# A change to a kernel

A Trainium2 kernel in raw Bass. Each change is traced through the code before it is run; then its result is given, and at the end why.

## The inputs

The reference program's inputs, by name, type and shape:

~~~text
L0_attn_x: float32 [2, 512, 256]
L0_attn_w_qkv: float32 [256, 768]
L0_attn_w_out: float32 [256, 256]
L0_attn_q_gamma: float32 [16]
L0_attn_k_gamma: float32 [16]
L0_ffn_w_gate: float32 [256, 1024]
L0_ffn_w_up: float32 [256, 1024]
L0_ffn_w_down: float32 [1024, 256]
L0_c: float32 [2, 256]
L0_wmod: float32 [256, 1536]
L1_attn_in_proj_w: float32 [512, 256]
L1_attn_gate_proj_w: float32 [512, 256]
L1_attn_out_proj_w: float32 [256, 512]
L1_attn_conv_weight: float32 [512, 4]
L1_attn_conv_bias: float32 [512]
L1_attn_dt_w: float32 [8, 64]
L1_attn_dt_b: float32 [8]
L1_attn_A_log: float32 [8, 64]
L1_attn_B: float32 [8, 64]
L1_attn_C: float32 [8, 64]
L1_attn_D: float32 [8, 64]
L1_ffn_W1: float32 [1024, 256]
L1_ffn_W2: float32 [256, 1024]
L1_ffn_W3: float32 [1024, 256]
L1_c: float32 [2, 256]
L1_wmod: float32 [256, 1536]
~~~

## The kernel

This version passes the check below. Parts that the changes do not touch are left out, as marked.

~~~python
from contextlib import ExitStack
import numpy as np
import concourse.bass as bass
from concourse import mybir
F32 = mybir.dt.float32
R32 = mybir.dt.float32r
I32 = mybir.dt.int32
BF16 = mybir.dt.bfloat16
ALU = mybir.AluOpType
ACT = mybir.ActivationFunctionType
AX = mybir.AxisListType
P = 128
NB, SEQ, D = 2, 512, 256
TT = SEQ // P
DC = D // P
NH, HD = 16, 16
HALF = HD // 2
HID = 1024
FC = HID // P
GB = FC // 4
INNER = 512
KC = INNER // P
SH, SHD = 8, 64
TAPS = 4
SLOT = 64
SHIFT = 3 * HD
HPG = 4
NG = NB * NH // HPG
GPB = NH // HPG
EARLY = 12
RING = 7
LN_EPS, RMS_EPS = 1e-5, 1e-6
RSQRT_GUESS = float(0x5F3759DF)
LOWEST = -3.0e38
NEG = -1.0e30
C_ID = 0
C_HAD = C_ID + P
C_MASK = C_HAD + P
C_COS = C_MASK + SEQ
C_SIN = C_COS + TT * HD
C_END = C_SIN + TT * HD
S_CONV, S_BIAS, S_ALOG, S_B, S_C, S_D, S_END = 0, 4, 5, 6, 7, 8, 9
def maxima_steps(g, lo, hi):
    return [("mx", g, n // TT, n % TT) for n in range(lo, hi)] if g < NG else []
def attention_steps(g):
    nxt = maxima_steps(g + 1, EARLY, HPG * TT)
    between = {1: [("pv", g - 1, 1), ("pv", g - 1, 2)] if g else [], 5: [("oN", g - 1)] if g else []}
    if g < 2:
        between[3] = [("qkv", 1, 2 * g)]
    if g == GPB + 1:
        between[3] = [("y", 0, 0, i) for i in range(TT // 2)]
    if g == NG - 2:
        between[7] = [("gu", 1, 0, 0), ("gu", 1, 0, 1)]
    scores = [("st", g, s, i) for s, n in ((0, 4), (1, 4), (2, 2)) for i in range(n)]
    steps = []
    for i, sc in enumerate(scores):
        steps += [sc] + nxt[i:i + 1] + between.get(i, [])
        if i == 7:
            if g < 2:
                steps.append(("qkv", 1, 2 * g + 1))
            if g != 2 and g + 2 < NG:
                steps.append(("T", g + 2))
        if i == 5 and g + 1 < NG:
            steps.append(("maxT", g + 1))
    if g == 2:
        steps.append(("T", g + 2))
    steps += [("pv", g, 0)] + maxima_steps(g + 2, 0, EARLY)
    if g == GPB:
        steps.append(("aT", 0))
    if g == GPB + 1:
        steps.append(("ln", 1, 0))
    return steps
def plan():
    def gu(n, b, lo, hi):
        return [("gu", n, b, f) for f in range(lo, hi)]
    def proj(b, lo, hi):
        return [("proj", b, k) for k in range(lo, hi)]
    def y(n, b):
        return [("y", n, b, i) for i in range(TT // 2)]
    s = [("ln", 0, 0), ("modT", 0, 0)] + [("qkv", 0, t) for t in range(TT)]
    s += [("modT", 0, 1), ("modT", 1, 0), ("modT", 1, 1), ("T", 0), ("gT", 0)]
    s += maxima_steps(0, 0, 16) + [("T", 1), ("maxT", 0), ("gT", 1)] + maxima_steps(1, 0, EARLY) + [("ln", 0, 1)]
    for g in range(NG):
        s += attention_steps(g)
    s += gu(1, 0, 2, 3) + [("pv", NG - 1, 1), ("pv", NG - 1, 2)] + gu(1, 0, 3, 4) + [("oN", NG - 1)] + gu(1, 0, 4, 5)
    s += [("aT", 1)] + y(0, 1) + gu(1, 0, 5, 7) + [("ln", 1, 1)] + gu(1, 0, 7, 8)
    s += gu(1, 1, 0, 5) + y(1, 0) + gu(1, 1, 5, 7) + [("ln", 2, 0)] + gu(1, 1, 7, 8)
    s += proj(0, 0, 4) + [("y", 1, 1, 0), ("dt", 0), ("y", 1, 1, 1), ("spread", 0)]
    s += [("y", 2, 0, 0), ("ln", 2, 1), ("y", 2, 0, 1)] + proj(1, 0, 2) + [("ln", 3, 0)] + proj(1, 2, 4)
    s += gu(3, 0, 0, 2) + [("dt", 1)] + gu(3, 0, 2, 3) + [("spread", 1), ("had",)] + gu(3, 0, 3, 8) + y(2, 1)
    s += [("y", 3, 0, 0), ("ln", 3, 1), ("y", 3, 0, 1)] + gu(3, 1, 0, 8) + y(3, 1)
    return s
def products(stage):
    k = stage[0]
    if k == "ln":
        return [("ln", stage[1], stage[2], c) for c in range(DC)]
    if k == "gT":
        return [("gT", stage[1], w) for w in range(2)]
    if k == "qkv":
        return [("qk",) + stage[1:], ("v",) + stage[1:]]
    if k == "T":
        return [(n, stage[1], j) for j in range(2) for n in ("qT", "kT")]
    if k in ("modT", "mx", "st", "maxT", "oN", "dt", "y"):
        return [stage]
    if k == "pv":
        return []
    if k == "aT":
        return [("aT", stage[1], c) for c in range(DC)]
    if k == "gu":
# ... lines 110 to 117 left out
def adaln_blocks(nc, x, wqkv, wout, gammas, wgu0, wdn0, wmod, cT, wproj, woutp, chan, dtw, dtb, wgu1, w2t, consts, spread_sel, out):
# ... lines 119 to 123 left out
    with ExitStack() as ctx:
        cursor = [(nc.sbuf_base + 31) // 32 * 32]
        def at(name, shape, dt=F32):
            n = int(np.prod(shape[1:])) * (2 if dt == BF16 else 4)
            t = nc.alloc_sbuf_tensor_at(name, shape, dt, offset=cursor[0])
            cursor[0] += (n + 31) // 32 * 32
            return t
# ... lines 131 to 140 left out
        silu_c = at("silu_c", [P, 2, DC, NB])
        modT = at("modT", [P, 2, 4, DC, NB])
        gates = at("gates", [P, 2, 2, NB, D])
        stats = at("stats", [P, TT, 6])
# ... lines 145 to 152 left out
        X = at("X", [P, NB * TT, D])
# ... lines 154 to 169 left out
        QT = at("QT", [P, 3, 2, SEQ], R32)
        KT = at("KT", [P, 3, 2, 2, SEQ], R32)
# ... lines 172 to 174 left out
        early = cursor[0]
        PTa = at("PTa", [P, HPG, SEQ])
        PTb = at("PTb", [P, HPG, SEQ])
        PTc = at("PTc", [P, HPG, SEQ // 2])
        oT = at("oT", [P, SEQ])
        junk = at("junk", [P, 2, SEQ], BF16)
        mx = at("mx", [P, 2, TT, HPG])
        negm = at("negm", [HPG, SEQ], R32)
        rc = at("rc", [P, TT, HPG])
        att_at = cursor[0]
        att = at("att", [P, TT, D])
# ... lines 186 to 189 left out
        sel_raw = nc.alloc_sbuf_tensor_at("sel_raw", [P, KC, P], F32, offset=aT_at)
        wq_raw = nc.alloc_sbuf_tensor_at("wq_raw", [P, DC, 3 * D], F32, offset=stage_at)
        cursor[0] = stage_at
        sq = at("sq", [P, TT, 2, NH, HD])
# ... lines 194 to 215 left out
        H = [H0, H1]
# ... lines 217 to 238 left out
        PT = [PTa, PTb, PTc]
        bank = [ctx.enter_context(nc.psum_tensor(f"bank{i}", [P, SEQ], F32)) for i in range(RING)]
        pv_bank = ctx.enter_context(nc.psum_tensor("pv_bank", [P, SEQ], F32))
        def sem(name):
            return ctx.enter_context(nc.semaphore(name))
        bank_full = [sem(f"bank_full{i}") for i in range(RING)]
        bank_free = [sem(f"bank_free{i}") for i in range(RING)]
        x_in = [sem(f"x_in{b}") for b in range(NB)]
        wq_in, cst_in, wout_in = sem("wq_in"), sem("cst_in"), sem("wout_in")
        ident_in = sem("ident_in")
        wmod_in = [sem(f"wmod_in{i}") for i in range(4)]
# ... lines 250 to 267 left out
            sem("decay_done"), sem("skip_done"), sem("y_done"), sem("comb_done"))
        w2_mixed = sem("w2_mixed")
        sel_done, rope_done = sem("sel_done"), sem("rope_done")
        def ps(u):
            return bank[place[u][0]]
        def claim(eng, u):
            if place[u][1]:
                eng.wait_ge(bank_free[place[u][0]], place[u][1])
        def filled(eng, u):
            eng.wait_ge(bank_full[place[u][0]], place[u][1] + 1)
        def read(eng, u):
            eng.wait_ge(bank_free[place[u][0]], place[u][1] + 1)
        def h_used(eng, n, b):
            filled(eng, (("v", b, TT - 1), ("up", 1, b, FC - 1), ("gt", b, KC - 1))[n])
        def fill(ins, u):
            ins.then_inc(bank_full[place[u][0]], 1)
        def free(ins, u):
            ins.then_inc(bank_free[place[u][0]], 1)
        block = ctx.enter_context(nc.Block())
        NCONST = 5
        @block.sync
        def _(sp):
            xv = x.rearrange("(b t p) d -> b p t d", b=NB, p=P)
            ov = out.rearrange("(b t p) d -> b p t d", b=NB, p=P)
            sp.dma_start(X[:, 0:TT, :], xv[0]).then_inc(x_in[0], 16)
            sp.dma_start(c_s[:], cT).then_inc(c_in, 16)
            sp.dma_start(cst[:, 0:P], consts[:, 0:P]).then_inc(ident_in, 16)
            sp.dma_start(wq_raw[:], wqkv).then_inc(wq_in, 16)
            def wmod_load(l, half):
                cols = slice(3 * D * half, 3 * D * (half + 1))
                sp.dma_start(wmod_s[:, l, :, cols], wmod[:, l, :, cols]).then_inc(wmod_in[2 * l + half], 16)
            wmod_load(0, 0)
            sp.dma_start(gam[:], gammas).then_inc(gam_in, 16)
            sp.dma_start(cst[:, P:], consts[:, P:]).then_inc(cst_in, 16)
            sp.dma_start(X[:, TT:2 * TT, :], xv[1]).then_inc(x_in[1], 16)
            wmod_load(0, 1)
            wmod_load(1, 0)
            wmod_load(1, 1)
            sp.dma_start(sel_raw[:], spread_sel).then_inc(sel_in, 16)
            sp.dma_start(ch[:], chan).then_inc(chan_in, 16)
            sp.dma_start(dtw_s[:], dtw).then_inc(chan_in, 16)
            sp.dma_start(dtb_s[:], dtb).then_inc(chan_in, 16)
            sp.dma_start(wout_s[:], wout).then_inc(wout_in, 16)
            def stage_load(i):
                src = wgu0[:, 2 * i:2 * i + 2] if i < 4 else wproj[:, 2 * (i - 4):2 * (i - 4) + 2] if i < 6 else wgu1[:, 2 * (i - 6):2 * (i - 6) + 2]
                if i >= 2:
                    sp.wait_ge(stage_split, i - 1)
                sp.dma_start(stage[:, i % 2], src).then_inc(stage_in[i % 2], 16)
            for g in range(NG):
                read(sp, ("maxT", g))
                for j in range(2):
                    sp.dma_start(QT[SHIFT:P:SLOT, g % 3, j, :].bitcast(F32), negm[2 * j:2 * j + 2, :].bitcast(F32)).then_inc(shift_in[g % 2], 16)
                if g == GPB:
                    sp.wait_ge(qk_split, NB * TT)
                    stage_load(0)
                    stage_load(1)
                if g >= NG - 2:
                    stage_load(g - NG + 4)
            filled(sp, ("st", NG - 1, 2, 1))
            sp.dma_start(wdn_s[:], wdn0).then_inc(wdn_in, 16)
            sp.dma_start(woutp_s[:], woutp).then_inc(woutp_in, 16)
            stage_load(4)
            stage_load(5)
            for i in range(6, 8):
                stage_load(i)
            sp.wait_ge(sparse_done, NB * GB)
            sp.dma_start(w2a[:], w2t).then_inc(w2_in, 16)
            for i in range(8, 10):
                stage_load(i)
            for b in range(NB):
                for i in range(TT // 2):
                    sp.wait_ge(x_done, 2 * (2 * 3 + b) + i + 1)
                    sp.dma_start(ov[b][:, 2 * i:2 * i + 2, :], X[:, TT * b + 2 * i:TT * b + 2 * i + 2, :]).then_inc(out_done, 16)
            sp.wait_ge(out_done, 16 * TT)
        @block.gpsimd
        def _(pool):
            g = nc.gpsimd
            chain = [0]
            def link(ins):
                chain[0] += 1
                ins.then_inc(pool_chain, 1)
                pool.wait_ge(pool_chain, chain[0])
            def rope(n):
                t = n % TT
                read(pool, ("qk", n // TT, t))
                if n == 0:
                    pool.wait_ge(rope_done, 1)
                else:
                    pool.wait_ge(roped, n)
                for lo, hi in ((0, HALF), (HALF, 0)):
# ... lines 358 to 362 left out
            def gate_columns(l):
                pool.wait_ge(gateT_done, 2 * l + 2)
                if l:
                    filled(pool, ("gT", l - 1, 1))
                g.tensor_copy(g_cols[:],
                              gateT[:, l].unsqueeze(4).broadcast_to([P, 2, DC, NB, P])).then_inc(g_cols_done, 1)
            def split_stage(i):
                half = stage[:, i % 2]
                if i < 4 or i >= 6:
                    j = i % 4 if i < 4 else i - 6
                    hi_t, lo_t = (gua_hi, gua_lo) if j < 2 else (gub_hi, gub_lo)
                    j = j % 2
                else:
                    hi_t, lo_t, j = pj_hi, pj_lo, i - 4
                pool.wait_ge(stage_in[i % 2], 16 * (i // 2 + 1))
                link(g.tensor_copy(hi_t[:, 2 * j:2 * j + 2], half))
                g.tensor_tensor(lo_t[:, 2 * j:2 * j + 2], half, hi_t[:, 2 * j:2 * j + 2].bitcast(F32), ALU.subtract).then_inc(stage_split, 1)
            def causal(gr, s, i):
                read(pool, ("st", gr, s, i))
                if s == 0:
                    v = PTa[:, i, 0:P].unsqueeze(1)
                elif s == 1:
                    v = PTb[:, i, :].rearrange("p (c k) -> p c k", k=P)[:, 0:4:3, :]
                else:
                    v = PTc[:, 2 * i:2 * i + 2, 0:P]
                g.affine_select(out=v, in_=v, compare_op=ALU.is_ge, fill=0.0, base=0,
                                pattern=[[0, v.shape[1]], [1, P]], channel_multiplier=-1).then_inc(causal_done, 1)
            def comb(b, k):
                n = KC * b + k
                pool.wait_ge(y_done, n + 1)
                read(pool, ("gt", b, k))
                g.tensor_tensor(gt[b][:, k], xc[b][:, k], gt[b][:, k], ALU.mult).then_inc(comb_done, 1)
# ... lines 395 to 403 left out
            gate_columns(1)
            for gr in range(NG):
                for s, n in ((0, 4), (1, 4), (2, 2)):
                    for i in range(n):
                        causal(gr, s, i)
                    if (gr, s) in ((0, 2), (1, 0), (1, 1), (1, 2)):
                        rope(TT + gr + s if gr else TT)
                    if gr == NG - 2 and s == 1:
                        for j in range(2):
# ... lines 413 to 444 left out
        def _(act):
            a = nc.scalar
            chain = [0]
            def link(ins):
                chain[0] += 1
                ins.then_inc(act_chain, 1)
                act.wait_ge(act_chain, chain[0])
            def ln(n, b):
                i, l, k = 2 * n + b, n // 2, 2 * (n % 2)
                read(act, ("modT", l, n % 2))
                if i:
                    act.wait_ge(h_done, i)
                if n:
                    h_used(act, n - 1, b)
                for c in range(DC):
                    u = ("ln", n, b, c)
                    filled(act, u)
                    sh, sc = modT[:, l, k, c, b:b + 1], modT[:, l, k + 1, c, b:b + 1]
                    a.activation(hf[:, c], ps(u)[:], ACT.Identity, bias=sh, scale=sc)
                    free(a.activation(h_hi[:, b, c], ps(u)[:], ACT.Identity, bias=sh, scale=sc), u)
            def qkv_in(n):
                b, t = n // TT, n % TT
                u, v = ("qk", b, t), ("v", b, t)
                filled(act, u)
                if b:
                    act.wait_ge(roped, n - TT + 1)
                a.activation(sq[:, t].rearrange("p a h d -> p (a h d)"), ps(u)[:], ACT.Square).then_inc(sq_done, 1)
                free(a.copy(qn[:, t].rearrange("p a h d -> p (a h d)"), ps(u)[:]), u)
                filled(act, v)
                if n == 0:
                    act.wait_ge(pool_consts, NCONST)
                free(a.copy(vp[:, b, t, :, 0:HD], ps(v)[:, 0:D].rearrange("p (h d) -> p h d", d=HD)), v)
            def qk_hi(n):
                t = n % TT
                act.wait_ge(scaled, n + 1)
                if n == TT:
                    filled(act, ("kT", GPB - 1, 1))
                a.copy(qkp[:, t, :, :, 0:HD], rr[:, t])
                a.copy(qkp[:, t, 0, :, 2 * HD:3 * HD], rr[:, t, 0])
                a.copy(qkp[:, t, 1, :, HD:2 * HD], rr[:, t, 1]).then_inc(qk_high, 1)
            def gates_out(l):
                for w in range(2):
                    u = ("gT", l, w)
                    filled(act, u)
                    free(a.copy(gates[:, l, w].rearrange("p b d -> p (b d)"), ps(u)[:]), u)
            def heads_out(gr):
                if gr >= 3:
                    filled(act, ("st", gr - 3, 2, 1))
                for j in range(2):
                    u, w = ("qT", gr, j), ("kT", gr, j)
                    filled(act, u)
                    free(a.copy(QT[:, gr % 3, j], ps(u)[:]), u)
                    filled(act, w)
                    a.copy(KT[0:SLOT, gr % 3, j, 0], ps(w)[0:SLOT])
                    free(a.copy(KT[SLOT:P, gr % 3, j, 1], ps(w)[SLOT:P]), w)
            def exps(gr, s):
                if gr:
                    act.wait_ge(pv_done, 3 * (gr - 1) + s + 1)
                for i in range((4, 4, 2)[s]):
                    u = ("st", gr, s, i)
                    filled(act, u)
                    if s < 2:
                        dst, src = PT[s][:, i], ps(u)[:]
                    else:
                        dst, src = PTc[:, 2 * i:2 * i + 2], ps(u)[:].rearrange("p (h q) -> p h q", h=2)
                    free(a.activation(dst, src, ACT.Exp), u)
            def aT_out(b):
                if b:
                    filled(act, ("y", 0, b - 1, 1))
                for c in range(DC):
                    u = ("aT", b, c)
                    filled(act, u)
                    free(a.copy(aT[:, c], ps(u)[:]), u)
            def gu(n, b, f):
                u = ("gate", n, b, f)
                filled(act, u)
                prev = f - 2 + FC * b
                if prev >= 0:
                    read(act, ("up", n, prev // FC, prev % FC))
                free(a.activation(sg[:, f % 2], ps(u)[:], ACT.Silu), u)
            def absolute(b, gb):
                n = GB * b + gb
                read(act, ("up", 1, b, 4 * gb + 3))
                if n:
                    act.wait_ge(sparse_done, n)
                else:
                    act.wait_ge(pv_done, 3 * NG)
                a.activation(ab[:], H[b][:, 4 * gb:4 * gb + 4], ACT.Abs).then_inc(abs_done, 1)
            def proj(b, k):
# ... lines 534 to 551 left out
            def conv_out(b, k):
                read(act, ("pj", b, k))
                a.activation(xc[b][:, k], acc[:, k % 2], ACT.Silu).then_inc(xc_done, 1)
            def softplus(b):
                u = ("dt", b)
                filled(act, u)
                if b:
                    act.wait_ge(dts_done, b)
                a.activation(sp_z[:], ps(u)[0:SH], ACT.Identity, bias=dtb_s[:, 0:1])
                free(a.activation(sp_e[:], ps(u)[0:SH], ACT.Abs, bias=dtb_s[:, 0:1]), u)
                read(act, u)
                a.activation(sp_e[:], sp_e[:], ACT.Exp, scale=-1.0).then_inc(sp_e_done, 1)
                act.wait_ge(sp_e_done, b + 1)
                a.activation(sp_l[:], sp_e[:], ACT.Ln, bias=1.0).then_inc(sp_l_done, 1)
            def spread(b):
                if b == 0:
                    link(a.activation(neg_a[:], ch[:, :, S_ALOG], ACT.Exp))
                    link(a.mul(neg_a[:], neg_a[:], -1.0))
                for k in range(KC):
                    n = KC * b + k
                    u = ("spread", b, k)
                    filled(act, u)
                    if n >= 2:
                        act.wait_ge(y_done, n - 1)
                    a.activation(decay[:, k % 2], ps(u)[:], ACT.Exp, scale=neg_a[:, k:k + 1]).then_inc(decay_done, 1)
                    a.activation(skip[:, k % 2], xc[b][:, k], ACT.Copy, scale=ch[:, k, S_D:S_D + 1]).then_inc(skip_done, 1)
            act.wait_ge(c_in, 16)
            a.activation(silu_c[:], c_s[:], ACT.Silu).then_inc(silu_c_done, 1)
            act.wait_ge(wq_in, 16)
            a.copy(wq_hi[:], wq_raw[:]).then_inc(wq_split_hi, 1)
            ln(0, 0)
            for n in range(TT):
                qkv_in(n)
            qk_hi(0)
            qk_hi(1)
            qk_hi(2)
            qk_hi(3)
            heads_out(0)
            gates_out(0)
            heads_out(1)
            gates_out(1)
            ln(0, 1)
            for gr in range(NG):
                exps(gr, 0)
                if gr < 2:
                    qkv_in(TT + 2 * gr)
                if gr == 2:
                    qk_hi(TT)
                    qk_hi(TT + 1)
                exps(gr, 1)
                if gr == NG - 2:
                    gu(1, 0, 0)
                    gu(1, 0, 1)
                if gr < 2:
                    qkv_in(TT + 2 * gr + 1)
                if gr == 2:
                    qk_hi(TT + 2)
                    qk_hi(TT + 3)
                    exps(gr, 2)
                if gr + 2 < NG:
                    heads_out(gr + 2)
                if gr != 2:
                    exps(gr, 2)
                if gr == GPB:
                    aT_out(0)
                if gr == GPB + 1:
                    ln(1, 0)
            for f in range(2, 5):
                gu(1, 0, f)
            aT_out(1)
            absolute(0, 0)
            gu(1, 0, 5)
            gu(1, 0, 6)
            ln(1, 1)
            gu(1, 0, 7)
            absolute(0, 1)
            for f in range(7):
                gu(1, 1, f)
                if f == 4:
                    absolute(1, 0)
            ln(2, 0)
            gu(1, 1, 7)
            absolute(1, 1)
            for k in range(KC):
                proj(0, k)
            softplus(0)
            spread(0)
            ln(2, 1)
            proj(1, 0)
            proj(1, 1)
            ln(3, 0)
            proj(1, 2)
            proj(1, 3)
            gu(3, 0, 0)
# ... lines 646 to 653 left out
            for f in range(3, FC):
                gu(3, 0, f)
            ln(3, 1)
            for f in range(FC):
                gu(3, 1, f)
        @block.vector
        def _(dve):
            v = nc.vector
            chain = [0]
            def link(ins):
                chain[0] += 1
                ins.then_inc(dve_chain, 1)
                dve.wait_ge(dve_chain, chain[0])
            def rsqrt(y, x, t):
                link(v.tensor_scalar(y.bitcast(I32), x.bitcast(I32), -0.5, RSQRT_GUESS, ALU.mult, ALU.add))
                for _ in range(3):
                    link(v.tensor_tensor(t, y, y, ALU.mult))
                    link(v.scalar_tensor_tensor(t, t, -0.5, x, ALU.mult, ALU.mult))
                    link(v.scalar_tensor_tensor(y, t, 1.5, y, ALU.add, ALU.mult))
            def ln_stats(n, b):
                i = 2 * n + b
                if n == 0:
                    dve.wait_ge(x_in[b], 16)
                if i:
                    dve.wait_ge(xn_done, i)
                for t in range(TT):
                    last = v.bn_stats(stats[:, t], X[:, TT * b + t])
                link(last)
                for t in range(TT):
                    last = v.bn_aggr(mv[:, t], stats[:, t])
                link(last)
                link(v.tensor_scalar(ln_ve[:], mv[:, :, 1], LN_EPS, None, ALU.add))
                rsqrt(ln_rs[:], ln_ve[:], nt[:, 0:TT])
                if i:
                    filled(dve, ("ln", (i - 1) // 2, (i - 1) % 2, DC - 1))
                for t in range(TT):
                    last = v.tensor_scalar(xn[:, t], X[:, TT * b + t], mv[:, t, 0:1], ln_rs[:, t:t + 1], ALU.subtract, ALU.mult)
                last.then_inc(xn_done, 1)
            def ln_lo(n, b):
                i = 2 * n + b
                read(dve, ("ln", n, b, DC - 1))
                v.tensor_tensor(h_lo[:, b], hf[:], h_hi[:, b].bitcast(F32), ALU.subtract).then_inc(h_done, 1)
            def mod_out(l, k):
                u = ("modT", l, k)
                n = 2 * l + k
                filled(dve, u)
                m = ps(u)[:, 0:12].rearrange("p (k c b) -> p k c b", k=3, c=DC)
                v.tensor_copy(modT[:, l, 2 * k], m[:, 0])
                v.tensor_scalar(modT[:, l, 2 * k + 1], m[:, 1], 1.0, None, ALU.add)
                if n:
                    dve.wait_ge(gateT_done, n)
                v.tensor_scalar(g_tmp[:, 0], m[:, 2], 0.25, None, ALU.max)
                v.tensor_scalar(g_tmp[:, 1], m[:, 2], -1.0, 0.25, ALU.mult, ALU.max)
                free(v.tensor_scalar(g_tmp[:, 2], m[:, 2], 0.0, 2.0, ALU.is_ge, ALU.mult), u)
                read(dve, u)
                link(v.tensor_tensor(g_tmp[:, 0], g_tmp[:, 0], g_tmp[:, 1], ALU.max))
                v.scalar_tensor_tensor(gateT[:, l, k], g_tmp[:, 2], -1.0, g_tmp[:, 0], ALU.add, ALU.mult).then_inc(gateT_done, 1)
            def rope_tables():
                dve.wait_ge(gam_in, 16)
                dve.wait_ge(cst_in, 16)
                for w in range(2):
                    s = HD ** -0.5 if w == 0 else 1.0
                    gm = gam[:, w].unsqueeze(1)
                    v.scalar_tensor_tensor(rope_c[:, :, w], cosv, s, gm.broadcast_to([P, TT, HD]), ALU.mult, ALU.mult)
                    for o, g0, sign in ((0, HALF, -1.0), (HALF, 0, 1.0)):
                        gs = gam[:, w, g0:g0 + HALF].unsqueeze(1).broadcast_to([P, TT, HALF])
                        last = v.scalar_tensor_tensor(rope_s[:, :, w, o:o + HALF], sinv[:, :, o:o + HALF], s * sign, gs, ALU.mult, ALU.mult)
                last.then_inc(rope_done, 1)
            def rms_cos(n):
                b, t = n // TT, n % TT
                dve.wait_ge(sq_done, n + 1)
                link(v.tensor_reduce(qk_ss[:, t], sq[:, t].rearrange("p a h d -> p (a h) d"), AX.X, ALU.add))
                read(dve, ("qk", b, t))
                if n == 0:
                    dve.wait_ge(rope_done, 1)
                tab = rope_c[:, t].unsqueeze(2).broadcast_to([P, 2, NH, HD])
                if b:
                    dve.wait_ge(qk_split, n - TT + 1)
                v.tensor_tensor(rr[:, t], qn[:, t], tab, ALU.mult).then_inc(cos_done, 1)
            def rms_scale(b, lo, hi):
                x = qk_ss[:, lo:hi].rearrange("p t h -> p (t h)")
                y = qk_rs[:, lo:hi].rearrange("p t h -> p (t h)")
                link(v.tensor_scalar(x, x, 1.0 / HD, RMS_EPS, ALU.mult, ALU.add))
                rsqrt(y, x, nt[:, 0:(hi - lo) * 2 * NH])
                for t in range(lo, hi):
                    dve.wait_ge(roped, TT * b + t + 1)
                    q = rr[:, t].rearrange("p a h d -> p (a h) d")
                    v.tensor_tensor(q, q, qk_rs[:, t].unsqueeze(2).broadcast_to([P, 2 * NH, HD]), ALU.mult).then_inc(scaled, 1)
            def qk_lo(n):
                t = n % TT
                dve.wait_ge(qk_high, n + 1)
                v.tensor_tensor(qkp[:, t, 0, :, HD:2 * HD], rr[:, t, 0], qkp[:, t, 0, :, 0:HD].bitcast(F32), ALU.subtract)
                v.tensor_tensor(qkp[:, t, 1, :, 2 * HD:3 * HD], rr[:, t, 1], qkp[:, t, 1, :, 0:HD].bitcast(F32),
                                ALU.subtract).then_inc(qk_split, 1)
            def maxima(gr, lo=0, hi=HPG * TT):
                for h in range(HPG):
                    for t in range(TT):
                        if gr >= NG or not lo <= TT * h + t < hi:
                            continue
                        u = ("mx", gr, h, t)
                        n = P * (t + 1)
                        filled(dve, u)
                        m = TT * h + t + TT * HPG * gr
                        if m >= 2:
                            read(dve, ("mx", (m - 2) // (TT * HPG), (m - 2) // TT % HPG, (m - 2) % TT))
                        free(v.tensor_tensor_reduce(out=junk[:, m % 2, 0:n], in0=ps(u)[:, 0:n], in1=mask[:, SEQ - n:SEQ], scale=1.0,
                                                    scalar=LOWEST, op0=ALU.add, op1=ALU.max,
                                                    accum_out=mx[:, gr % 2, t, h:h + 1]), u)
            def negate(gr):
                u = ("maxT", gr)
                filled(dve, u)
                if gr:
                    dve.wait_ge(shift_in[(gr - 1) % 2], 32 * ((gr - 1) // 2 + 1))
                free(v.tensor_scalar(negm[:], ps(u)[0:HPG], -1.0, None, ALU.mult), u)
            def pv_out(gr):
                dve.wait_ge(pv_done, 3 * gr + 3)
                if gr:
                    filled(dve, ("oN", gr - 1))
                v.tensor_copy(oT[:], pv_bank[:]).then_inc(pv_free, 1)
            def normalise(gr):
                u = ("oN", gr)
                gb = gr % GPB
                filled(dve, u)
                if gr == 0:
                    filled(dve, ("gT", 1, 1))
                if gr == GPB:
                    filled(dve, ("aT", 0, DC - 1))
                if gr:
                    read(dve, ("oN", gr - 1))
                m = ps(u)[:].rearrange("p (t h e) -> p t h e", t=TT, h=HPG)
                link(v.reciprocal(rc[:], m[:, :, :, HD]))
                dst = att[:, :, gb * HPG * HD:(gb + 1) * HPG * HD].rearrange("p t (h d) -> p t h d", d=HD)
                free(v.tensor_tensor(dst, m[:, :, :, 0:HD], rc[:].unsqueeze(3).broadcast_to([P, TT, HPG, HD]), ALU.mult), u)
            def residual(n, b, halves=(0, 1)):
                l, k = n // 2, n % 2
                for i in halves:
                    u = ("y", n, b, i)
                    filled(dve, u)
                    if 2 * (2 * n + b) + i:
                        dve.wait_ge(x_done, 2 * (2 * n + b) + i)
                    gt_b = gates[:, l, k, b].unsqueeze(1).broadcast_to([P, 2, D])
                    free(v.tensor_tensor(yt[:], ps(u)[:].rearrange("p (t d) -> p t d", t=2), gt_b, ALU.mult), u)
                    read(dve, u)
                    xs = X[:, TT * b + 2 * i:TT * b + 2 * i + 2]
                    v.tensor_tensor(xs, xs, yt[:], ALU.add).then_inc(x_done, 1)
                dve.wait_ge(x_done, 2 * (2 * n + b) + halves[-1] + 1)
            def hidden(n, b, f):
                u = ("up", n, b, f)
                filled(dve, u)
                read(dve, ("gate", n, b, f))
                free(v.tensor_tensor(H[b][:, f], ps(u)[:], sg[:, f % 2], ALU.mult), u)
# ... lines 805 to 826 left out
            def conv(b, k):
# ... lines 828 to 832 left out
                for j in range(TAPS - 2, -1, -1):
# ... lines 834 to 836 left out
                    if j:
                        link(last)
                    else:
                        free(last, u)
            def softplus(b):
                dve.wait_ge(sp_e_done, b + 1)
                if b:
                    dve.wait_ge(dts_done, b)
                    filled(dve, ("spread", b - 1, KC - 1))
                link(v.tensor_scalar(sp_u[:], sp_e[:], 1.0, -1.0, ALU.add, ALU.add))
                link(v.tensor_tensor(sp_u[:], sp_e[:], sp_u[:], ALU.subtract))
                dve.wait_ge(sp_l_done, b + 1)
                link(v.tensor_tensor(sp_u[:], sp_l[:], sp_u[:], ALU.add))
                link(v.scalar_tensor_tensor(sp_z[:], sp_z[:], 0.0, sp_u[:], ALU.max, ALU.add))
                link(v.tensor_copy(dts[0:SH], sp_z[:]))
                v.tensor_tensor(dts[32:32 + SH], sp_z[:], dts[0:SH].bitcast(F32), ALU.subtract).then_inc(dts_done, 1)
            def mix(b, k):
                n = KC * b + k
                u = ("spread", b, k)
                filled(dve, u)
                dve.wait_ge(decay_done, n + 1)
                dve.wait_ge(skip_done, n + 1)
                free(v.scalar_tensor_tensor(drive[:], ps(u)[:], ch[:, k, S_B:S_B + 1], xc[b][:, k], ALU.mult, ALU.mult), u)
                read(dve, u)
                if n:
                    dve.wait_ge(y_done, n)
                link(v.tensor_tensor_scan(state[:], decay[:, k % 2], drive[:], 0.0, ALU.mult, ALU.add))
                v.scalar_tensor_tensor(xc[b][:, k], state[:], ch[:, k, S_C:S_C + 1], skip[:, k % 2], ALU.mult, ALU.add).then_inc(y_done, 1)
            ln_stats(0, 0)
            dve.wait_ge(wq_split_hi, 1)
            v.tensor_tensor(wq_lo[:], wq_raw[:], wq_hi[:].bitcast(F32), ALU.subtract).then_inc(wq_split, 1)
            mod_out(0, 0)
            ln_lo(0, 0)
            rope_tables()
            rms_cos(0)
            rms_cos(1)
            rms_scale(0, 0, 2)
            rms_cos(2)
            rms_cos(3)
            qk_lo(0)
            qk_lo(1)
            rms_scale(0, 2, 4)
            qk_lo(2)
            qk_lo(3)
            mod_out(0, 1)
            mod_out(1, 0)
            mod_out(1, 1)
            dve.wait_ge(sel_in, 16)
            v.tensor_copy(sel[:], sel_raw[:]).then_inc(sel_done, 1)
            maxima(0)
            negate(0)
            ln_stats(0, 1)
            maxima(1, 0, EARLY)
            ln_lo(0, 1)
            for gr in range(NG):
                maxima(gr + 1, EARLY, 14)
                if gr:
                    pv_out(gr - 1)
                maxima(gr + 1, 14, 16)
                if gr < 2:
                    rms_cos(TT + 2 * gr)
                if gr + 1 < NG:
                    negate(gr + 1)
                if gr:
                    normalise(gr - 1)
                if gr == GPB + 1:
                    residual(0, 0)
                    ln_stats(1, 0)
                if gr < 2:
                    rms_cos(TT + 2 * gr + 1)
                if gr == 1:
                    rms_scale(1, 0, TT)
                if gr == 2:
                    for t in range(TT):
                        qk_lo(TT + t)
                if gr == GPB + 2:
                    hidden(1, 0, 0)
                    hidden(1, 0, 1)
                maxima(gr + 2, 0, EARLY)
                if gr == GPB + 1:
                    ln_lo(1, 0)
            hidden(1, 0, 2)
            pv_out(NG - 1)
            hidden(1, 0, 3)
            normalise(NG - 1)
            hidden(1, 0, 4)
            sparsify(0, 0, 0)
            residual(0, 1)
            hidden(1, 0, 5)
            ln_stats(1, 1)
            hidden(1, 0, 6)
            sparsify(0, 0, 1)
            ln_lo(1, 1)
            hidden(1, 0, 7)
            sparsify(0, 0, 2)
            sparsify(0, 0, 3)
            for f in range(4):
                hidden(1, 1, f)
                sparsify(0, 1, f)
            hidden(1, 1, 4)
            for part in range(4):
                sparsify(1, 0, part)
            residual(1, 0)
            ln_stats(2, 0)
            hidden(1, 1, 5)
            hidden(1, 1, 6)
            ln_lo(2, 0)
            hidden(1, 1, 7)
            v.memset(dts[:].bitcast(F32), 0.0)
# ... lines 946 to 951 left out
            softplus(0)
            residual(1, 1)
            for k in range(KC):
                mix(0, k)
            ln_stats(2, 1)
            residual(2, 0, (0,))
            ln_lo(2, 1)
            residual(2, 0, (1,))
            ln_stats(3, 0)
            conv(1, 0)
            conv(1, 1)
            ln_lo(3, 0)
            conv(1, 2)
            conv(1, 3)
# ... lines 966 to 973 left out
            for f in range(3, FC):
                hidden(3, 0, f)
            residual(2, 1)
            ln_stats(3, 1)
            residual(3, 0, (0,))
            ln_lo(3, 1)
            residual(3, 0, (1,))
            for f in range(FC):
                hidden(3, 1, f)
            residual(3, 1)
        @block.tensor
        def _(pe):
            mm, tr = nc.tensor.matmul, nc.tensor.transpose
            def mm3(dst, a_hi, a_lo, b_hi, b_lo, first, last):
                mm(dst, a_hi, b_hi, start=first, stop=False)
                mm(dst, a_hi, b_lo, start=False, stop=False)
                return mm(dst, a_lo, b_hi, start=False, stop=last)
            def ln(n, b):
                pe.wait_ge(xn_done, 2 * n + b + 1)
                if n == 0 and b == 0:
                    pe.wait_ge(ident_in, 16)
                for c in range(DC):
                    u = ("ln", n, b, c)
                    claim(pe, u)
                    for t in range(TT):
                        last = tr(ps(u)[:, P * t:P * t + P], xn[:, t, P * c:P * c + P], ident)
                    fill(last, u)
            def mod_T(l, half):
                pe.wait_ge(wmod_in[2 * l + half], 16)
                pe.wait_ge(silu_c_done, 1)
                u = ("modT", l, half)
                claim(pe, u)
                for kind in range(3):
                    for c in range(DC):
                        o, w = NB * (DC * kind + c), D * (3 * half + kind) + P * c
                        for kc in range(DC):
                            last = mm(ps(u)[:, o:o + NB], wmod_s[:, l, kc, w:w + P], silu_c[:, l, kc], start=kc == 0, stop=kc == DC - 1)
                fill(last, u)
            def gates_T(l):
                pe.wait_ge(g_cols_done, l + 1)
                for w in range(2):
                    u = ("gT", l, w)
                    claim(pe, u)
                    for b in range(NB):
                        for c in range(DC):
                            o = D * b + P * c
                            last = tr(ps(u)[:, o:o + P], g_cols[:, w, c, b], ident)
                    fill(last, u)
            def qkv(b, t):
                if t == 0:
                    pe.wait_ge(h_done, b + 1)
                    pe.wait_ge(wq_split, 1)
                for u, o, n in ((("qk", b, t), 0, 2 * D), (("v", b, t), 2 * D, D)):
                    claim(pe, u)
                    for c in range(DC):
                        ts = slice(P * t, P * t + P)
                        last = mm3(ps(u)[:, 0:n], h_hi[:, b, c, ts], h_lo[:, b, c, ts],
                                   wq_hi[:, c, o:o + n], wq_lo[:, c, o:o + n], c == 0, c == DC - 1)
                    fill(last, u)
# ... lines 1033 to 1045 left out
            def score_max(gr, h, t):
                u = ("mx", gr, h, t)
                claim(pe, u)
                s = gr % 3
                if h % 2 == 0 and t == 0:
                    read(pe, ("qT", gr, h // 2))
                    read(pe, ("kT", gr, h // 2))
                fill(mm(ps(u)[:, 0:P * (t + 1)], QT[:, s, h // 2, P * t:P * t + P], KT[:, s, h // 2, h % 2, 0:P * (t + 1)],
                        start=True, stop=True), u)
            def max_T(gr):
                u = ("maxT", gr)
                read(pe, ("mx", gr, HPG - 1, TT - 1))
                claim(pe, u)
                for t in range(TT):
                    last = tr(ps(u)[0:HPG, P * t:P * t + P], mx[:, gr % 2, t], ident)
                fill(last, u)
            def scores(gr, s, i):
                u = ("st", gr, s, i)
                w = gr % 3
                claim(pe, u)
                if s == 0 and i == 0:
                    pe.wait_ge(shift_in[gr % 2], 32 * (gr // 2 + 1))
                parts = (((i, 0, 0),), ((i, 1, 0), (i, 3, 384)), ((2 * i, 2, 0), (2 * i + 1, 2, 256)))[s]
                for h, c, o in parts:
                    n = SEQ - P * c
                    last = mm(ps(u)[:, o:o + n], KT[:, w, h // 2, h % 2, P * c:P * c + P], QT[:, w, h // 2, P * c:SEQ],
                              start=True, stop=True)
                fill(last, u)
            def probs_v(gr, s):
                b = gr // GPB
                pe.wait_ge(causal_done, 10 * gr + (4, 8, 10)[s])
                if s == 0 and gr:
                    pe.wait_ge(pv_free, gr)
                for c in ((0,), (1, 3), (2,))[s]:
                    o = 384 if c == 3 else 0
                    n = SEQ - P * c
                    for h in range(HPG):
                        last = mm(pv_bank[32 * h:32 * h + 32, P * c:SEQ], vp[:, b, c, HPG * (gr % GPB) + h, :],
                                  PT[s][:, h, o:o + n], start=c == 0, stop=c == 2, tile_position=(0, 32 * h))
                last.then_inc(pv_done, 1)
            def out_T(gr):
                u = ("oN", gr)
                pe.wait_ge(pv_free, gr + 1)
                claim(pe, u)
                for t in range(TT):
                    last = tr(ps(u)[:, P * t:P * t + P], oT[:, P * t:P * t + P], ident)
                fill(last, u)
            def att_T(b):
                read(pe, ("oN", GPB * b + GPB - 1))
                for c in range(DC):
                    u = ("aT", b, c)
                    claim(pe, u)
                    for t in range(TT):
                        last = tr(ps(u)[:, P * t:P * t + P], att[:, t, P * c:P * c + P], ident)
                    fill(last, u)
# ... lines 1101 to 1124 left out
            def gate_up(n, b, f):
                if f == 0:
                    pe.wait_ge(h_done, 2 * n + b + 1)
                if f % 2 == 0 and b == 0:
                    pe.wait_ge(stage_split, (1 if n == 1 else 7) + f // 2)
                hi, lo = (gua_hi, gua_lo) if f < 4 else (gub_hi, gub_lo)
                for w, nm in enumerate(("gate", "up")):
                    u = (nm, n, b, f)
                    claim(pe, u)
                    for c in range(DC):
                        last = mm3(ps(u)[:], hi[:, f % 4, w, c], lo[:, f % 4, w, c], h_hi[:, b, c], h_lo[:, b, c], c == 0, c == DC - 1)
                    fill(last, u)
            def proj(b, k):
                if k == 0:
                    pe.wait_ge(h_done, 4 + b + 1)
                if b == 0 and k % 2 == 0:
                    pe.wait_ge(stage_split, 5 + k // 2)
                for w, nm in enumerate(("pj", "gt")):
                    u = (nm, b, k)
                    claim(pe, u)
                    for c in range(DC):
                        last = mm3(ps(u)[:], pj_hi[:, k, w, c], pj_lo[:, k, w, c], h_hi[:, b, c], h_lo[:, b, c], c == 0, c == DC - 1)
                    fill(last, u)
            def dt(b):
                u = ("dt", b)
                claim(pe, u)
                pe.wait_ge(chan_in, 48)
                pe.wait_ge(xc_done, KC * (b + 1))
                for k in range(KC):
                    last = mm(ps(u)[0:SH], dtw_s[:, k], xc[b][:, k], start=k == 0, stop=k == KC - 1)
                fill(last, u)
            def spread(b):
                pe.wait_ge(dts_done, b + 1)
                pe.wait_ge(sel_done, 1)
                for k in range(KC):
                    u = ("spread", b, k)
                    claim(pe, u)
                    fill(mm(ps(u)[:], sel[:, k], dts[:], start=True, stop=True), u)
            def hadamard():
                pe.wait_ge(w2_mixed, 1)
                for i in range(FC // 2):
                    u = ("had", i)
                    claim(pe, u)
                    for c in range(2):
                        last = mm(ps(u)[:, D * c:D * c + D], had, w2b[:, 2 * i + c], start=True, stop=True)
                    fill(last, u)
# ... lines 1171 to 1188 left out
def spreading():
    c = np.zeros((P, KC, P), np.float32)
    for k in range(KC):
        for m in range(P):
            h = (P * k + m) // SHD
            c[h, k, m] = c[32 + h, k, m] = 1
    return c
def kernel(**inputs):
# ... lines 1197 to 1199 left out
    def rows(a):
        return a.reshape(-1, P, a.shape[-1]).transpose(1, 0, 2)
    def pair_up(a, b):
        both = np.stack([a, b]).reshape(2, DC, P, -1, P)
        return both.transpose(2, 3, 0, 1, 4)
# ... lines 1205 to 1210 left out
    arrays = {
# ... lines 1212 to 1214 left out
        "gammas": np.tile(np.stack([w["L0_attn_q_gamma"], w["L0_attn_k_gamma"]])[None], (P, 1, 1)),
# ... lines 1216 to 1231 left out
    args = [nc.dram_tensor(k, v.shape, mybir.dt.from_np(v.dtype), kind="ExternalInput").ap() for k, v in arrays.items()]
    out = nc.dram_tensor("out_0", (NB * SEQ, D), F32, kind="ExternalOutput").ap()
# ... lines 1234 to 1237 left out
~~~

## The check

Each version is built for the chip and then run in the instruction-level simulator with its race detector on. The run must end, and the outputs must be finite and agree with the reference within bounds. A version can fail by a data race, a semaphore race, a deadlock, NaN or inf, wrong values, a read of memory that it has not written, or a refusal by the build. The simulator fills memory that was never written with NaN and refuses most reads of bytes that still belong to an earlier tile.

## Change 1, to the kernel above

~~~diff
--- before.py
+++ after.py
@@ -27,7 +27,6 @@
 HPG = 4
 NG = NB * NH // HPG
 GPB = NH // HPG
-EARLY = 12
 RING = 7
 LN_EPS, RMS_EPS = 1e-5, 1e-6
 RSQRT_GUESS = float(0x5F3759DF)
@@ -43,32 +42,34 @@
 def maxima_steps(g, lo, hi):
     return [("mx", g, n // TT, n % TT) for n in range(lo, hi)] if g < NG else []
 def attention_steps(g):
-    nxt = maxima_steps(g + 1, EARLY, HPG * TT)
+    nxt = maxima_steps(g + 1, 0, HPG * TT)
     between = {1: [("pv", g - 1, 1), ("pv", g - 1, 2)] if g else [], 5: [("oN", g - 1)] if g else []}
     if g < 2:
         between[3] = [("qkv", 1, 2 * g)]
     if g == GPB + 1:
         between[3] = [("y", 0, 0, i) for i in range(TT // 2)]
     if g == NG - 2:
+        between[1] += [("ln", 1, 0)]
         between[7] = [("gu", 1, 0, 0), ("gu", 1, 0, 1)]
     scores = [("st", g, s, i) for s, n in ((0, 4), (1, 4), (2, 2)) for i in range(n)]
-    steps = []
+    steps = nxt[:6]
+    nxt = nxt[6:]
     for i, sc in enumerate(scores):
-        steps += [sc] + nxt[i:i + 1] + between.get(i, [])
+        take = 2 if i in (0, 4) else 1
+        steps += [sc] + nxt[:take] + between.get(i, [])
+        nxt = nxt[take:]
         if i == 7:
             if g < 2:
                 steps.append(("qkv", 1, 2 * g + 1))
             if g != 2 and g + 2 < NG:
                 steps.append(("T", g + 2))
-        if i == 5 and g + 1 < NG:
-            steps.append(("maxT", g + 1))
+    if g + 1 < NG:
+        steps.append(("maxT", g + 1))
     if g == 2:
         steps.append(("T", g + 2))
-    steps += [("pv", g, 0)] + maxima_steps(g + 2, 0, EARLY)
+    steps.append(("pv", g, 0))
     if g == GPB:
         steps.append(("aT", 0))
-    if g == GPB + 1:
-        steps.append(("ln", 1, 0))
     return steps
 def plan():
     def gu(n, b, lo, hi):
@@ -77,9 +78,9 @@
         return [("proj", b, k) for k in range(lo, hi)]
     def y(n, b):
         return [("y", n, b, i) for i in range(TT // 2)]
-    s = [("ln", 0, 0), ("modT", 0, 0)] + [("qkv", 0, t) for t in range(TT)]
+    s = [("modT", 0, 0), ("ln", 0, 0)] + [("qkv", 0, t) for t in range(TT)]
     s += [("modT", 0, 1), ("modT", 1, 0), ("modT", 1, 1), ("T", 0), ("gT", 0)]
-    s += maxima_steps(0, 0, 16) + [("T", 1), ("maxT", 0), ("gT", 1)] + maxima_steps(1, 0, EARLY) + [("ln", 0, 1)]
+    s += maxima_steps(0, 0, 16) + [("T", 1), ("maxT", 0), ("gT", 1), ("ln", 0, 1)]
     for g in range(NG):
         s += attention_steps(g)
     s += gu(1, 0, 2, 3) + [("pv", NG - 1, 1), ("pv", NG - 1, 2)] + gu(1, 0, 3, 4) + [("oN", NG - 1)] + gu(1, 0, 4, 5)
@@ -292,11 +293,11 @@
             sp.dma_start(X[:, 0:TT, :], xv[0]).then_inc(x_in[0], 16)
             sp.dma_start(c_s[:], cT).then_inc(c_in, 16)
             sp.dma_start(cst[:, 0:P], consts[:, 0:P]).then_inc(ident_in, 16)
-            sp.dma_start(wq_raw[:], wqkv).then_inc(wq_in, 16)
             def wmod_load(l, half):
                 cols = slice(3 * D * half, 3 * D * (half + 1))
                 sp.dma_start(wmod_s[:, l, :, cols], wmod[:, l, :, cols]).then_inc(wmod_in[2 * l + half], 16)
             wmod_load(0, 0)
+            sp.dma_start(wq_raw[:], wqkv).then_inc(wq_in, 16)
             sp.dma_start(gam[:], gammas).then_inc(gam_in, 16)
             sp.dma_start(cst[:, P:], consts[:, P:]).then_inc(cst_in, 16)
             sp.dma_start(X[:, TT:2 * TT, :], xv[1]).then_inc(x_in[1], 16)
@@ -593,6 +594,8 @@
             ln(0, 1)
             for gr in range(NG):
                 exps(gr, 0)
+                if gr == NG - 2:
+                    ln(1, 0)
                 if gr < 2:
                     qkv_in(TT + 2 * gr)
                 if gr == 2:
@@ -614,8 +617,6 @@
                     exps(gr, 2)
                 if gr == GPB:
                     aT_out(0)
-                if gr == GPB + 1:
-                    ln(1, 0)
             for f in range(2, 5):
                 gu(1, 0, f)
             aT_out(1)
@@ -863,9 +864,9 @@
                 link(v.tensor_tensor_scan(state[:], decay[:, k % 2], drive[:], 0.0, ALU.mult, ALU.add))
                 v.scalar_tensor_tensor(xc[b][:, k], state[:], ch[:, k, S_C:S_C + 1], skip[:, k % 2], ALU.mult, ALU.add).then_inc(y_done, 1)
             ln_stats(0, 0)
+            mod_out(0, 0)
             dve.wait_ge(wq_split_hi, 1)
             v.tensor_tensor(wq_lo[:], wq_raw[:], wq_hi[:].bitcast(F32), ALU.subtract).then_inc(wq_split, 1)
-            mod_out(0, 0)
             ln_lo(0, 0)
             rope_tables()
             rms_cos(0)
@@ -873,9 +874,9 @@
             rms_scale(0, 0, 2)
             rms_cos(2)
             rms_cos(3)
+            rms_scale(0, 2, 4)
             qk_lo(0)
             qk_lo(1)
-            rms_scale(0, 2, 4)
             qk_lo(2)
             qk_lo(3)
             mod_out(0, 1)
@@ -886,19 +887,23 @@
             maxima(0)
             negate(0)
             ln_stats(0, 1)
-            maxima(1, 0, EARLY)
-            ln_lo(0, 1)
             for gr in range(NG):
-                maxima(gr + 1, EARLY, 14)
+                maxima(gr + 1, 0, 8)
+                if gr == 0:
+                    ln_lo(0, 1)
                 if gr:
                     pv_out(gr - 1)
-                maxima(gr + 1, 14, 16)
+                maxima(gr + 1, 8, 12)
+                if gr == NG - 2:
+                    ln_lo(1, 0)
                 if gr < 2:
                     rms_cos(TT + 2 * gr)
+                maxima(gr + 1, 12, 14)
+                if gr:
+                    normalise(gr - 1)
+                maxima(gr + 1, 14, 16)
                 if gr + 1 < NG:
                     negate(gr + 1)
-                if gr:
-                    normalise(gr - 1)
                 if gr == GPB + 1:
                     residual(0, 0)
                     ln_stats(1, 0)
@@ -909,12 +914,9 @@
                 if gr == 2:
                     for t in range(TT):
                         qk_lo(TT + t)
-                if gr == GPB + 2:
+                if gr == NG - 2:
                     hidden(1, 0, 0)
                     hidden(1, 0, 1)
-                maxima(gr + 2, 0, EARLY)
-                if gr == GPB + 1:
-                    ln_lo(1, 0)
             hidden(1, 0, 2)
             pv_out(NG - 1)
             hidden(1, 0, 3)
~~~

### Trace

**Step 1, the diff in order.**
- `EARLY` goes.
- `attention_steps`: `mx(g+1)` now runs wholly inside stage g, six units before the first score. `maxT` moves to the end, `ln(1,0)` moves into stage 6, and the `mx(g+2)` tail goes. This alters bank placement.
- `plan`: `modT(0,0)` goes before `ln(0,0)`, and the early `mx(1)` goes.
- Sync: `wq_raw` is loaded after the first `wmod` part.
- ACT: `ln(1,0)` moves to `gr == 6`, after `exps(6,0)`.
- DVE prologue: `mod_out(0,0)` is earlier, and `rms_scale(0,2,4)` precedes `qk_lo(0)`.
- DVE loop: maxima in four parts, `ln_lo` moved, `normalise` before `negate`. `residual(0,0)` stays after `negate`.

**Step 2, are all sixteen maxima issued once?** Six come first. Then i=0 takes 2, i=1..3 take 1 each, i=4 takes 2, and i=5..7 take 1 each: 6+2+3+2+3 = 16. DVE consumes 0-8, 8-12, 12-14, 14-16 in the same order. The counts match.

**Step 3, the prologue.** PE waits for `wmod_in[0]` and `silu_c_done`. ACT raises the latter before it waits for `wq_in`, and the DMA order on sync has no waits between these loads. DVE fills `modT` before the `wq_lo` split, while ACT's `ln(0,0)` needs `read(act, ("modT", 0, 0))`, reached after `wq_hi`. No wait points backwards. `rms_scale(0,2,4)` needs `roped` up to 4, which comes from Pool after ACT's `qkv_in`. ACT's `qk_hi(0)` waits for `scaled >= 1`, raised earlier. `qk_lo(0)` still waits for `qk_high >= 1`. The reorder closes.

**Step 4, first trip, g = 0.** PE order is mx0..5, st0, mx6, mx7, st1, mx8, st2, mx9, st3, mx10, qk, v, st4 and so on. DVE drains mx0..7, then `ln_lo(0,1)` needs ACT's `ln(0,1)`, which precedes `exps(0,0)`. `rms_cos(4)` needs `sq_done >= 5`, raised by `qkv_in(4)` after `exps(0,0)`. ACT itself frees qk and v, so neither stays held behind DVE work. This trip runs.

**Step 5, does overwriting `mx[:, gr % 2]` race?** Writing `mx(g+1)` reuses the slot of g-1. DVE passed `negate(g-1)`, which waits `filled(dve, ("maxT", g-1))`, so the transpose that read the slot has completed. Ordered.

**Step 6, g = 6 with `ln(1,0)`.** Counting units from mx0 = 0: mx1..5 = 1-5, st0 6, mx6 7, mx7 8, st1 9, mx8 10, ln c0 11, ln c1 12, st2 13, mx9 14, st3 15, mx10 16, st4 17, mx11 18. If seven banks go round, mx11 needs ln c0 freed. ACT frees it after st3 (15), already issued by then. DVE's `ln_lo(1,0)` then has its `read`. `xn_done >= 3` came from `ln_stats(1,0)` at gr 5. After mx15 come gate0, up0, gate1, up1, st8, st9, maxT. up0 is held until after `negate(7)`, but maxT is only 5 units later, within a ring of 7. This stage fits.

**Step 7, g = 5 with `y(0,0)`.** This is another place where DVE holds banks over its own waits. Stage 5 counts: mx0..5 = 0-5, st0 6, mx6 7, mx7 8, st1 9, mx8 10, pv without a unit, st2 11, mx9 12, st3 13, mx10 14, y0 15, y1 16, st4 17, mx11 18, mx12 19, st5 20, mx13 21, oN(4) 22, st6 23, mx14 24, st7 25, mx15 26, four heads units 27-30, st8 31, st9 32, maxT(6) 33.

y0 is freed only in `residual`, by `free(v.tensor_tensor(yt[:], ps(u)[:]...` on DVE. The DVE order at gr 5 is maxima up to 14, `normalise(4)`, maxima 14-16, `negate(6)`, then `residual(0, 0)`. So y0 stays held until oN(4), mx14, mx15 and maxT(6) have been filled.

Is its bank needed before that? 22 - 15 = 7, exactly `RING = 7`. With units placed in turn, `out_T(4)` runs `claim(pe, u)` for oN(4) on y0's bank and waits for y0's `bank_free`. DVE sits in `normalise(4)` at `filled(dve, u)` for oN(4). PE waits for DVE and DVE for PE.

**Step 8, did the old plan have this distance?** Old stage 5: st0 0, mx12 1, st1 2, mx13 3, st2 4, mx14 5, st3 6, mx15 7, y0 8, y1 9, st4 10, st5 11, oN 12, maxT 13, st6 14, st7 15. oN and maxT sat 4 and 5 after y0, while the first reuse is st7 at 7. DVE could reach `residual` in time. The change widened the gap to 7 and 18, while `residual` kept its place behind `negate`. That agrees with a rotating ring.

**Step 9, how sure is the placement?** The lines that form `place` are left out (110-117 or nearby). Printed lines show a static bank and a use count per unit, with `bank` of length `RING`. A placement in turn is the natural reading. A scheme that skips held banks would need y0 and y1 set aside over units 17 to 33, leaving five banks for the rest. Nothing printed suggests it.

**Step 10, remaining places.** At g = 2, maxT(3) precedes `T(4)`. `qk_lo` follows `negate(3)`, and ACT reaches `qk_hi` after `exps(2,0)` and `exps(2,1)`, so `T(4)` gets its data. `pv_out(g-1)` needs pv parts 1 and 2, placed after mx8, whose bank is that of mx3, already drained. `normalise` ahead of `negate` matches oN ahead of maxT on PE. `h_hi[:, 0]` in `ln(1,0)` is guarded by `h_used`.

**Step 11, weighing.** No race was found in the moved reads. The bank cycle in stage 5 depends on no timing: PE claims oN(4) on the bank of y0, whose release stands behind oN(4) on the in-order Vector queue. Forecast: the run stops in stage 5 with PE and DVE waiting on each other. The left-out placement code is the remaining doubt.

Verdict before the run: it deadlocks (chance of passing: 8 in 100).

### Result

The version deadlocked.

~~~text
DeadlockException: Deadlock detected!
simulate(): machine quiescent with 39 timeline(s) still parked — deadlock:
  core 0 I-177: parked on SemWait { wait: SyncWait { sync_type: semaphore, id: 109, ant_name: Some("bank_free2"), wait_mode: sem_ge_imm, wait_value: Some(36), wait_reg: None }, receive_overhead_ns: 0 }
  core 0 I-1842: parked on SemWait { wait: SyncWait { sync_type: semaphore, id: 105, ant_name: Some("bank_full5"), wait_mode: sem_ge_imm, wait_value: Some(34), wait_reg: None }, receive_overhead_ns: 11 }
  core 0 I-3524: parked on SemWait { wait: SyncWait { sync_type: semaphore, id: 112, ant_name: Some("bank_free5"), wait_mode: sem_ge_imm, wait_value: Some(33), wait_reg: None }, receive_overhead_ns: 29 }
  core 0 I-398: parked on SemWait { wait: SyncWait { sync_type: semaphore, id: 113, ant_name: Some("bank_free6"), wait_mode: sem_ge_imm, wait_value: Some(34), wait_reg: None }, receive_overhead_ns: 35 }
[cut]
~~~

## Trying a fix

Step 7 found it. With units in turn, oN(4) is unit 236 and y0 unit 229, both on bank 5. PE's claim is `bank_free5` at 33; DVE's `filled` is `bank_full5` at 34. `bank_free2` at 36 is sync reading maxT(6), unit 247.

~~~diff
--- before.py
+++ after.py
@@ -900,4 +900,6 @@
                     rms_cos(TT + 2 * gr)
                 maxima(gr + 1, 12, 14)
+                if gr == GPB + 1:
+                    residual(0, 0)
                 if gr:
                     normalise(gr - 1)
@@ -906,5 +908,4 @@
                     negate(gr + 1)
                 if gr == GPB + 1:
-                    residual(0, 0)
                     ln_stats(1, 0)
                 if gr < 2:
~~~

`residual(0, 0)` now follows mx13, at 21 in stage 5, and frees y0 and y1 before oN(4) at 22 and st6 at 23 claim their banks. `ln_stats(1, 0)` keeps its place behind the finished sum. In stage 6 ACT frees both ln banks, and up0 at 28 is next claimed at 35, after maxT(7) at 33. The risk is an order in stage 6 or later that never ran, or an alias of `yt` in left-out lines. Chance of passing: 88 in 100.

The patched version passed the check.

The run confirms that releasing y0 and y1 after mx13 ends the deadlock, and that no later order it reached fails in the simulator; the patched version was not run on a chip. The patch cures the fault. It gives up having `normalise(4)`, the last two maxima and `negate(6)` ahead of the residual sum on the Vector queue, and keeps the rest of the change. The possible alias of `yt` was a doubt about left-out lines.

## Why change 1 failed

The rule comes from the code: `claim` on a bank needs the release of that bank's previous unit, and each engine's queue runs in order. So a release may not stand behind a wait that only the unit that claims its bank next, or PE work after that claim, can meet. Before the change, oN(4) came four units after y0, fewer than `RING = 7`, so it claimed another bank. On a chip (not run) the same semaphore waits could not be met; the Trainium skill lists an unsatisfiable set of waits as a cause of hangs.

The trace in hindsight. The forecast of the trace was right. Step 7 decided it, and its offsets hold when recounted, as do those of steps 6 and 8. Step 9 rested on the left-out placement lines and took placement in turn as a natural reading; the failing run bears it out for these units, since the counts from the start give the printed bank and both values. The patched version supports step 6's finding that the moved `ln(1,0)` fits stage 6, in the simulator only.

To carry over. When a static issue plan over a ring of PSUM banks is reordered, count the units between each result and the last unit its consumer waits for before releasing it. With placement in turn, a distance of the ring size or more closes a cycle unless the release is moved ahead of that wait.
